# Mixture-of-experts layer, two attention layers and a block-quantised feed-forward

A Trainium2 kernel in raw Bass, and a series of changes to it. Each change is traced through the code, then its result is given.

After a setup stage, the kernel runs SLOT_TILES expert tiles and then 16 token tiles of 128 rows, each in its own software pipeline. In the token stage PE does the matmuls and transposes into the eight banks of `ps`, ACT does Tanh, Exp and most copies out of PSUM, and DVE does the mixing, softmax sums, residuals and quantisation. Each engine has its own `token_step(t)`, which works on tiles t + 1, t, t - 1 and t - 2 in a fixed sequence, with the middle trips in a hardware loop. Most buffers exist once and the PSUM banks are reused within a step. Semaphores that count finished work, such as `mt_ps`, `qk_set` and `v_set`, order the engines, and `Steps` orders dependent DVE instructions.

## The inputs

The reference program's inputs, by name, type and shape:

~~~text
x: float32 [32, 64, 256]
cond_256: float32 [32, 64]
L0_cond_rms_w: float32 [256]
L0_cond_wg_W: float32 [256, 8]
L0_cond_wg_b: float32 [8]
L0_cond_gg_W: float32 [64, 8]
L0_cond_gg_b: float32 [8]
L0_cond_W1: float32 [8, 256, 512]
L0_cond_b1: float32 [8, 512]
L0_cond_W2: float32 [8, 512, 512]
L0_cond_b2: float32 [8, 512]
L0_cond_W3: float32 [8, 512, 256]
L0_cond_b3: float32 [8, 256]
L0_attn_Wq: float32 [256, 1024]
L0_attn_bq: float32 [1024]
L0_attn_Wk: float32 [256, 1024]
L0_attn_bk: float32 [1024]
L0_attn_Wv: float32 [256, 1024]
L0_attn_bv: float32 [1024]
L0_attn_Wo: float32 [1024, 256]
L0_attn_bo: float32 [256]
L0_cond2_Wqkv: float32 [768, 256]
L0_cond2_bqkv: float32 [768]
L0_cond2_Wout: float32 [256, 256]
L0_cond2_bout: float32 [256]
L0_cond2_Wc1: float32 [256, 320]
L0_cond2_bc1: float32 [256]
L0_cond2_Wc2: float32 [16, 256]
L0_cond2_bc2: float32 [16]
L0_cond2_We1: float32 [256, 64]
L0_cond2_be1: float32 [256]
L0_cond2_We2: float32 [256, 256]
L0_cond2_be2: float32 [256]
L0_cond2_ln_g: float32 [256]
L0_cond2_ln_b: float32 [256]
L0_ffn_weight: float32 [256, 256]
L0_ffn_bias: float32 [256]
L0_ffn_delta_w: float32 [256, 8]
L0_ffn_delta_act: float32 [1]
~~~

## The kernel

This version passes the check below. Parts that the changes do not touch are left out, as marked.

~~~python
from contextlib import ExitStack
import numpy as np
import concourse.bass as bass
from concourse import mybir
F32 = mybir.dt.float32
BF16 = mybir.dt.bfloat16
I32 = mybir.dt.int32
ALU = mybir.AluOpType
ACT = mybir.ActivationFunctionType
X = mybir.AxisListType.X
P = 128
BATCH, SEQ, HID, COND = 32, 64, 256, 64
TOK = BATCH * SEQ
TT = TOK // P
KH = HID // P
EXP, MID, TOPK = 8, 512, 2
KM = MID // P
SLOT_TILES = -(-((TOPK * TOK + EXP * (P - 1)) // P) // 2) * 2
H1, D1 = 16, 64
C1 = H1 * D1 // P
H2, D2 = 16, 16
C2 = H2 * D2 // P
PAIR = 2 * D2
HALF = H1 // 2
GATE_PAD = 32
BLK = 32
NBLK = HID // BLK
LN2 = float(np.log(2.0))
FI = 0.3 * 0.7
RMS_EPS, LN_EPS, MOD_EPS = 1e-6, 1e-5, 1e-8
TINY, FP4_MAX = 1e-30, 6.0
ROUND = 1.5 * 2.0 ** 22
NEG = -3.0e38
EXPONENT = 0x7F800000
COLS = dict(rms=KH, wg=KH * EXP, b1=EXP * KM, b2=EXP * KM, bq=C1, bk=C1, bq2=C2, bk2=2 * C2, wc2=KH * H2, pe=KH * SEQ)
ROWS = dict(bo=HID, bout=HID, bffn=HID, bc2=H2, delta=1)
HALF_ROWS = dict(bv=HALF * D1, bv2=HALF * D2)
SETUP_ROWS = dict(be2=HID, ln_g=HID, ln_b=HID)
AUG = dict(cond=BATCH, gg=EXP, wc1=HID, we1=HID)
AUG_K = COND + 2
def offsets(fields):
    out, at = {}, 0
    for name, width in fields.items():
        out[name] = (at, at + width)
        at += width
    return out, at
def l2_slot(g, odd, r):
    return 8 * (g % 2) + 4 * (g // 2) + 2 * odd + r
def exists(t, n):
    return not isinstance(t, int) or 0 <= t < n
def later(t):
    return not isinstance(t, int) or t > 0
class Steps:
    def __init__(self, engine, sem, base=0):
        self.engine, self.sem, self.base, self.n = engine, sem, base, 0
    def __call__(self, instruction):
        instruction.then_inc(self.sem, 1)
        self.n += 1
        self.engine.wait_ge(self.sem, self.base + self.n)
def build(nc, t_in, out):
    ctx = ExitStack()
    with ctx:
        sb = lambda name, shape, dt=F32: ctx.enter_context(nc.sbuf_tensor(name, shape, dt))
        sem = lambda name: ctx.enter_context(nc.semaphore(name))
        dram = lambda name, shape, dt: nc.dram_tensor(name, shape, dt, kind="Internal").ap()
# ... lines 66 to 68 left out
        wk = sb("wk", [P, KH, H1 * D1])
        wv = sb("wv", [P, KH, H1 * D1])
        wo = sb("wo", [P, C1, HID])
        col_off, col_n = offsets(COLS)
# ... lines 73 to 83 left out
        before = sb("before", [P, P], BF16)
        ones = sb("ones", [P, P], BF16)
        causal = sb("causal", [P, SEQ])
        weight_of = sb("weight_of", [P, TOPK, TT])
# ... lines 88 to 105 left out
            def __init__(self, at, end):
                self.at, self.end = at, end
            def __call__(self, *shape, parts=P):
                n = int(np.prod(shape))
                assert self.at + n <= self.end
                ap = arena[0:parts, self.at:self.at + n]
                self.at += n
                if len(shape) == 2:
                    ap = ap.rearrange("p (a b) -> p a b", b=shape[1])
                if len(shape) == 3:
                    ap = ap.rearrange("p (a b c) -> p a b c", b=shape[1], c=shape[2])
                return ap
        SETUP_FROM = 3
# ... lines 119 to 155 left out
        lo_hot = r(TOPK * TT * P // 2).bitcast(BF16).rearrange("p (n q) -> p n q", q=P)
        hi_hot = r(TOPK * TT * SLOT_TILES // 2).bitcast(BF16).rearrange("p (n j) -> p n j", j=SLOT_TILES)
        hi_ids = r(TOPK * TT * SLOT_TILES).bitcast(BF16).rearrange("p (n h j) -> p n h j", h=2, j=SLOT_TILES)
        w_raw, w_delta = r(KH, HID), r(KH, NBLK)
        w_q, w_tmp, w_mag = (x_t[:, 1, n * 512:(n + 1) * 512].rearrange("p (k n) -> p k n", k=KH) for n in range(3))
        w_amax, w_scale, w_inv = r(KH, NBLK), r(KH, NBLK), r(KH, NBLK)
        srow = lambda name: setup_rows[0:BATCH, set_off[name][0]:set_off[name][1]]
        MOE_EARLY = SETUP_FROM
# ... lines 164 to 166 left out
        wout2 = r(C2, HID)
        yg = r(TOPK, HID)
        m_rows, m_t = r(HID), r(KH, P)
        q_t, k_t = r(C1, P), r(C1, P)
        v = r(2, HALF * D1)
# ... lines 172 to 186 left out
        ps = ctx.enter_context(nc.psum_tensor("ps", [P, 8, 512], F32))
# ... lines 188 to 198 left out
        ident_set = sem("ident_set")
        mask_set = sem("mask_set")
        dve_step = sem("dve_step")
        gate_ps = sem("gate_ps")
        var_set = sem("var_set")
        root_set = sem("root_set")
        expo_set = sem("expo_set")
        masks_set = sem("masks_set")
        rank_ps = sem("rank_ps")
        slots_set = sem("slots_set")
        experts_set = sem("experts_set")
        fhid_ps = sem("fhid_ps")
        fhid_set = sem("fhid_set")
        fp_ps = sem("fp_ps")
        fvar_set = sem("fvar_set")
        froot_set = sem("froot_set")
        fp_set = sem("fp_set")
        ft_ps = sem("ft_ps")
        ft_set = sem("ft_set")
        falog_ps = sem("falog_ps")
        falog_set = sem("falog_set")
        faexp_set = sem("faexp_set")
        fa_set = sem("fa_set")
        fat_ps = sem("fat_ps")
        tanh_set = sem("tanh_set")
        pow_set = sem("pow_set")
        wq_set = sem("wq_set")
        wqt_ps = sem("wqt_ps")
        setup_done = sem("setup_done")
        x_gathered = sem("x_gathered")
        xt_ps = sem("xt_ps")
        xt_set = sem("xt_set")
        l1_ps = sem("l1_ps")
        h1_set = sem("h1_set")
        h1t_ps = sem("h1t_ps")
        h1t_set = sem("h1t_set")
        l2_ps = sem("l2_ps")
        h2_set = sem("h2_set")
        h2t_ps = sem("h2t_ps")
        h2t_set = sem("h2t_set")
        y_ps = sem("y_ps")
        y_set = sem("y_set")
        y_stored = sem("y_stored")
        l2w_loaded = sem("l2w_loaded")
        y_gathered = sem("y_gathered")
        x_tile = sem("x_tile")
        m_set = sem("m_set")
        mt_ps = sem("mt_ps")
        mt_set = sem("mt_set")
        qk_ps = sem("qk_ps")
        qk_set = sem("qk_set")
        v_ps = sem("v_ps")
        vb_set = sem("vb_set")
        v_set = sem("v_set")
        s1_ps = sem("s1_ps")
        exp1_set = sem("exp1_set")
        p1_set = sem("p1_set")
        pt1_ps = sem("pt1_ps")
# ... lines 257 to 302 left out
        SMALL = 5
# ... lines 304 to 316 left out
            def expert(e):
                at = e * E_SIZE
                for name, off, k, n in (("w1", W1_AT, KH, MID), ("w2", W2_AT, KM, MID), ("w3", W3_AT, KM, HID)):
                    sp.dma_start(arena[:, at + off:at + off + k * n].rearrange("p (k n) -> p k n", n=n),
                                 t_in[name][e].rearrange("(k p) n -> p k n", p=P)).then_inc(moe_loaded, 16)
# ... lines 322 to 348 left out
        def _(pool):
            pool.memset(ident[:, :], 0.0).then_inc(ident_set, 1)
            pool.memset(causal[:, :], 1.0).then_inc(ident_set, 1)
            pool.memset(before[:, :], 1.0).then_inc(ident_set, 1)
            pool.memset(ones[:, :], 1.0).then_inc(consts_set, 1)
            for table, pattern, cm in ((iota_m8, [[0, TT], [1, EXP]], 0), (tile_start, [[P, SLOT_TILES]], 0),
                                       (iota_lo, [[1, P]], 0), (iota_hi, [[1, SLOT_TILES]], 0),
                                       (iota_row, [[0, TOPK], [1, TT]], 0), (iota_p, [[0, 1]], 1)):
                pool.iota(table, pattern=pattern, base=-EXP if table is iota_m8 else 0, channel_multiplier=cm,
                          allow_small_or_imprecise_dtypes=True).then_inc(consts_set, 1)
            pool.wait_ge(ident_set, 3)
            pool.affine_select(out=ident[:, :], in_=ident[:, :], compare_op=ALU.not_equal, fill=1.0, base=0,
# ... lines 361 to 390 left out
        def _(pe):
# ... lines 392 to 420 left out
            mm(bank(2, TT * EXP), before[:, :], maskb[:, :], start=True, stop=True)
            mm(bank(3, TT * EXP), ones[:, :], maskb[:, :], start=True, stop=True).then_inc(rank_ps, 1)
            pe.wait_ge(hot_set, 1)
            for n in range(TOPK * TT):
# ... lines 425 to 442 left out
            for b in range(4):
                last = mm(bank(b), ones_f, x_t[0:BATCH, 0, b * 512:(b + 1) * 512], start=True, stop=True)
            last.then_inc(fat_ps, 1)
            pe.wait_ge(wq_set, 1)
# ... lines 447 to 452 left out
            def turn_x(j):
                pe.wait_ge(x_gathered, 16 * (j + 1))
                for k in range(KH):
                    last = pe.transpose(ps[:, 5, k * P:(k + 1) * P], xg[:, k * P:(k + 1) * P], ident[:, :])
                last.then_inc(xt_ps, 1)
            def layer1(j):
                e = pe.value_load(tile_expert[0:1, bass.ds(j, 1)], min_val=0, max_val=EXP - 1)
                pe.wait_ge(moe_loaded, 48 * (e + 1))
                pe.wait_ge(xt_set, j + 1)
                at = e * E_SIZE + W1_AT
                for k in range(KH):
                    last = mm(bank(0), xg_t[:, k, :], flat[:, bass.ds(at + k * MID, MID)], start=k == 0, stop=k == KH - 1)
                last.then_inc(l1_ps, 1)
            def turn(src, b, ready, done, j):
                pe.wait_ge(ready, j + 1)
                for k in range(KM):
                    last = pe.transpose(ps[:, b, k * P:(k + 1) * P], src[:, k * P:(k + 1) * P], ident[:, :])
                last.then_inc(done, 1)
            def layer2(j):
                e = pe.value_load(tile_expert[0:1, bass.ds(j, 1)], min_val=0, max_val=EXP - 1)
                pe.wait_ge(h1t_set, j + 1)
                at = e * E_SIZE + W2_AT
                for k in range(KM):
                    last = mm(bank(2), h1_t[:, k, :], flat[:, bass.ds(at + k * MID, MID)], start=k == 0, stop=k == KM - 1)
                last.then_inc(l2_ps, 1)
            def layer3(j):
                e = pe.value_load(tile_expert[0:1, bass.ds(j, 1)], min_val=0, max_val=EXP - 1)
                pe.wait_ge(h2t_set, j + 1)
                if later(j):
                    pe.wait_ge(y_set, j)
                at = e * E_SIZE + W3_AT
                for k in range(KM):
                    last = mm(bank(4, HID), h2_t[:, k, :], flat[:, bass.ds(at + k * HID, HID)], start=k == 0, stop=k == KM - 1)
                last.then_inc(y_ps, 1)
            def expert_step(j):
                if exists(j, SLOT_TILES):
                    layer2(j)
                if exists(j - 1, SLOT_TILES):
                    layer3(j - 1)
                if exists(j, SLOT_TILES):
                    turn(h2, 3, h2_set, h2t_ps, j)
                if exists(j + 1, SLOT_TILES):
                    turn(h1, 1, h1_set, h1t_ps, j + 1)
                if exists(j + 2, SLOT_TILES):
                    layer1(j + 2)
                if exists(j + 3, SLOT_TILES):
                    turn_x(j + 3)
            pe.wait_ge(setup_done, 1)
            for j in range(-3, 2):
                expert_step(j)
            with pe.Fori(2, SLOT_TILES - 3) as j:
                expert_step(j)
            for j in range(SLOT_TILES - 3, SLOT_TILES + 1):
                expert_step(j)
            pe.wait_ge(w1_loaded, 16 * 4)
            pe.wait_ge(y_set, SLOT_TILES)
            def halves():
                return [(s, slice(s * SEQ, (s + 1) * SEQ)) for s in range(2)]
            def take_wait(b):
                mm(ps[:, b, 0:1], ones[:, :], ones[:, 0:1], start=True, stop=True)
            def l1_turn_m(t):
                pe.wait_ge(m_set, t + 1)
                for k in range(KH):
                    last = pe.transpose(ps[:, 0, k * P:(k + 1) * P], m_rows[:, k * P:(k + 1) * P], ident[:, :])
                last.then_inc(mt_ps, 1)
            def l1_q_or_k(t, wt):
                for n, b in enumerate((3, 0)):
                    if wt is wk:
                        pe.wait_ge(qk_set, 4 * t + n + 1)
                    elif n == 0:
                        pe.wait_ge(mt_set, t + 1)
                    for c in range(4):
                        f = (n * 4 + c) * P
                        for k in range(KH):
                            last = mm(ps[:, b, c * P:(c + 1) * P], wt[:, k, f:f + P], m_t[:, k, :],
                                      start=k == 0, stop=k == KH - 1)
                    last.then_inc(qk_ps, 1)
            def l1_v(t):
                for (s, q), b in zip(halves(), (3, 0)):
                    pe.wait_ge(qk_set, 4 * t + 3 + s)
                    for k in range(KH):
                        for r in range(2):
                            last = mm(ps[r * SEQ:(r + 1) * SEQ, b, :], m_t[:, k, q], wv[:, k, r * 512:(r + 1) * 512],
                                      start=k == 0, stop=k == KH - 1, tile_position=(0, r * SEQ))
                    last.then_inc(v_ps, 1)
            def l1_scores(t):
                pe.wait_ge(qk_set, 4 * t + 4)
                pe.wait_ge(vb_set, 2 * t + 2)
                take_wait(3)
                for g in range(2):
                    rows_ = slice(g * D1, (g + 1) * D1)
                    for cm in range(4):
                        for r in range(2):
                            c = 4 * r + cm
                            for s, q in halves():
                                last = mm(slot(S1, 8 * g + 2 * cm + r)[q, :], q_t[rows_, c, q], k_t[rows_, c, q],
                                          start=True, stop=True, tile_position=(g * D1, s * SEQ))
                last.then_inc(s1_ps, 1)
            def turn_p(p, banks, done):
                for m in range(HALF):
                    last = pe.transpose(banks[m // 4][:, m % 4 * P:(m % 4 + 1) * P],
                                        p[:, 2 * m:2 * m + 2, :], ident[:, :])
                    if m % 4 == 3:
                        last.then_inc(done, 1)
            def l1_turn_p(t):
                pe.wait_ge(p1_set, t + 1)
                if later(t):
                    pe.wait_ge(ob_set, t)
                    pe.wait_ge(x1t_set, t)
                turn_p(p1, T1, pt1_ps)
            def l1_context(t):
                pe.wait_ge(pt1_set, 2 * t + 2)
                pe.wait_ge(v_set, t + 1)
                take_wait(1)
                for r in range(2):
                    rows_ = slice(r * SEQ, (r + 1) * SEQ)
                    for cm in range(4):
                        for s, q in halves():
                            for g in range(2):
                                at, h = cm * P + s * SEQ, 2 * cm + g
                                last = mm(ps[g * D1:(g + 1) * D1, 1 + r, at:at + SEQ], v[rows_, s, h * D1:(h + 1) * D1],
                                          pt1[rows_, 4 * g + cm, q], start=True, stop=True, tile_position=(r * SEQ, g * D1))
                    last.then_inc(ctx_ps, 1)
            def l1_out(t):
                pe.wait_ge(ctx_set, 2 * t + 2)
                for c in range(C1):
                    last = mm(bank(1, HID), ctx_t[:, c, :], wo[:, c, :], start=c == 0, stop=c == C1 - 1)
                last.then_inc(o_ps, 1)
            def l1_turn_x1(t):
                pe.wait_ge(x1_set, t + 1)
                for k in range(KH):
                    last = pe.transpose(ps[:, 2, k * P:(k + 1) * P], x1[:, k * P:(k + 1) * P], ident[:, :])
                last.then_inc(x1t_ps, 1)
            def l2_qk(t):
                pe.wait_ge(x1t_set, t + 1)
                for b, wt, chunks in ((4, wq2, C2), (5, wk2, 2 * C2)):
                    for c in range(chunks):
                        for k in range(KH):
                            last = mm(ps[:, b, c * P:(c + 1) * P], wt[:, k, c * P:(c + 1) * P], x1_t[:, k, :],
                                      start=k == 0, stop=k == KH - 1)
                    last.then_inc(qk2_ps, 1)
            def l2_hidden(t):
                if later(t):
                    pe.wait_ge(a_set, t)
                for c in range(KH):
                    dst = ps[:, 6, c * P:(c + 1) * P]
                    for k in range(KH):
                        mm(dst, wc1[:, k, c * P:(c + 1) * P], x1_t[:, k, :], start=k == 0, stop=False)
                    last = mm(dst, part("wc1", AUG_K)[:, c * P:(c + 1) * P],
                              part("cond", AUG_K)[:, bass.ds(2 * t, 2)].unsqueeze(2).to_broadcast([AUG_K, 2, SEQ]),
                              start=False, stop=True)
                last.then_inc(hc_ps, 1)
            def l2_coherence_v(t):
                pe.wait_ge(hc_set, t + 1)
                wc2 = col("wc2").rearrange("p (k n) -> p k n", k=KH)
                for k in range(KH):
                    mm(ps[:, 6, HID:HID + H2], hc_t[:, k, :], wc2[:, k, :], start=k == 0, stop=k == KH - 1)
                for s, q in halves():
                    for k in range(KH):
                        for r in range(2):
                            last = mm(ps[r * SEQ:(r + 1) * SEQ, 6, s * P:(s + 1) * P], x1_t[:, k, q],
                                      wv2[:, k, r * P:(r + 1) * P], start=k == 0, stop=k == KH - 1,
                                      tile_position=(0, r * SEQ))
                last.then_inc(v2_ps, 1)
            def l2_scores(t):
                pe.wait_ge(qk2_set, 2 * t + 2)
                take_wait(4)
                for g in range(4):
                    if g >= 2:
                        pe.wait_ge(s2_part, 2 * t + g - 1)
                        take_wait(2)
                    rows_ = slice(g * PAIR, (g + 1) * PAIR)
                    for odd in range(2):
                        for r in range(2):
                            for s, q in halves():
                                last = mm(slot(S2, l2_slot(g, odd, r))[q, :], q2_t[rows_, r, q],
                                          k2_t[rows_, odd * C2 + r, q], start=True, stop=True,
                                          tile_position=(g * PAIR, s * SEQ))
                    if g < 2:
                        last.then_inc(s2_part, 1)
                last.then_inc(s2_ps, 1)
            def l2_turn_p(t):
                pe.wait_ge(p2_set, t + 1)
                pe.wait_ge(v2_set, t + 1)
                if later(t):
                    pe.wait_ge(fin_set, t)
                turn_p(p2, T2, pt2_ps)
            def l2_context(t):
                pe.wait_ge(pt2_set, 2 * t + 2)
                take_wait(4)
                for r in range(2):
                    rows_ = slice(r * SEQ, (r + 1) * SEQ)
                    for s, q in halves():
                        for odd in range(2):
                            for g in range(4):
                                last = mm(ps[g * PAIR:(g + 1) * PAIR, 4 + r, s * SEQ:(s + 1) * SEQ], v2[rows_, s, 2 * g + odd, :],
                                          pt2[rows_, l2_slot(g, odd, r) // 2, q], start=odd == 0, stop=odd == 1,
                                          tile_position=(r * SEQ, g * PAIR))
                last.then_inc(out2_ps, 1)
            def l2_out(t):
                pe.wait_ge(out2_set, t + 1)
                for c in range(C2):
                    last = mm(bank(6, HID), out2_t[:, c, :], wout2[:, c, :], start=c == 0, stop=c == C2 - 1)
                last.then_inc(a_ps, 1)
            def l2_turn_q(t):
                pe.wait_ge(xq_set, t + 1)
                for k in range(KH):
                    last = pe.transpose(ps[:, 7, k * P:(k + 1) * P], xq[:, k * P:(k + 1) * P], ident[:, :])
                last.then_inc(xqt_ps, 1)
            def l2_ffn(t):
                pe.wait_ge(xqt_set, t + 1)
                for k in range(KH):
                    last = mm(bank(7, HID), xq_t[:, k, :], wffn[:, k, :], start=k == 0, stop=k == KH - 1)
                last.then_inc(f_ps, 1)
            def token_step(t):
                l1, ahead, l2, end = exists(t, TT), exists(t + 1, TT), exists(t - 1, TT), exists(t - 2, TT)
                if l2:
                    l2_qk(t - 1)
                if end:
                    l2_turn_q(t - 2)
                if l2:
                    l2_hidden(t - 1)
                if end:
                    l2_ffn(t - 2)
                if l2:
                    l2_coherence_v(t - 1)
                    l2_scores(t - 1)
                if l1:
                    l1_turn_p(t)
                if ahead:
                    l1_turn_m(t + 1)
                    l1_q_or_k(t + 1, wq)
                if l1:
                    l1_context(t)
                if ahead:
                    l1_q_or_k(t + 1, wk)
                if l1:
                    l1_out(t)
                if l2:
                    l2_turn_p(t - 1)
                if ahead:
                    l1_v(t + 1)
                if l1:
                    l1_turn_x1(t)
                if l2:
                    l2_context(t - 1)
                    l2_out(t - 1)
                if ahead:
                    l1_scores(t + 1)
            token_step(-1)
            token_step(0)
            pe.wait_ge(l2w_loaded, 16 * 5)
            token_step(1)
            with pe.Fori(2, TT - 1) as t:
                token_step(t)
            for t in range(TT - 1, TT + 2):
                token_step(t)
        @block.scalar
        def _(act):
            f = act.activation
            act.wait_ge(xt_loaded, 16)
            for k in range(KH):
                f(sq_t[:, k, :], x_t[:, k, :], ACT.Square).then_inc(squared, 1)
            act.wait_ge(gate_ps, 1)
            act.copy(gate_t, bank(0)).then_inc(gatet_set, 1)
            act.wait_ge(var_set, 1)
            f(rstd, var, ACT.Sqrt).then_inc(root_set, 1)
            act.wait_ge(expo_set, 1)
            f(expo, expo, ACT.Exp).then_inc(expo_set, 1)
            act.wait_ge(fhid_ps, 1)
# ... lines 723 to 738 left out
            def copy_x(j):
                act.wait_ge(xt_ps, j + 1)
                act.copy(xg_t[:, :, :], ps[:, 5, 0:KH * P].rearrange("p (k q) -> p k q", k=KH)).then_inc(xt_set, 1)
            def relu(dst, b, bias, ready, done, j):
                e = act.value_load(tile_expert[0:1, bass.ds(j, 1)], min_val=0, max_val=EXP - 1)
                act.wait_ge(ready, j + 1)
                at = col_off[bias][0]
                for k in range(KM):
                    last = f(dst[:, k, :], ps[:, b, k * P:(k + 1) * P], ACT.Relu, bias=cols[:, bass.ds(e * KM + at + k, 1)])
                last.then_inc(done, 1)
            def expert_step(j):
                if exists(j, SLOT_TILES):
                    relu(h2_t, 3, "b2", h2t_ps, h2t_set, j)
                if exists(j + 1, SLOT_TILES):
                    relu(h1_t, 1, "b1", h1t_ps, h1t_set, j + 1)
                if exists(j + 3, SLOT_TILES):
                    if exists(j + 2, SLOT_TILES) and (not isinstance(j, int) or j > -3):
                        act.wait_ge(l1_ps, j + 3)
                    copy_x(j + 3)
# ... lines 758 to 763 left out
            act.wait_ge(y_ps, SLOT_TILES)
            def l1_m(t):
                act.wait_ge(mt_ps, t + 1)
                act.copy(m_t, ps[:, 0, 0:KH * P].rearrange("p (k q) -> p k q", k=KH)).then_inc(mt_set, 1)
            def l1_q_or_k(t, dst, bias, at):
                for n in range(2):
                    act.wait_ge(qk_ps, 4 * t + at + n + 1)
                    for c in range(4):
                        cc = n * 4 + c
                        last = f(dst[:, cc, :], ps[:, (3, 0)[n], c * P:(c + 1) * P], ACT.Tanh, bias=col(bias)[:, cc:cc + 1])
                    last.then_inc(qk_set, 1)
            def l1_v(t):
                act.wait_ge(vb_set, 2 * t + 2)
                f(v, v, ACT.Tanh).then_inc(v_set, 1)
            def l1_exp(t):
                act.wait_ge(s1_ps, t + 1)
                for n in range(2):
                    f(e1[:, 8 * n:8 * n + 8, :], heads(S1[n]), ACT.Exp, scale=D1 ** -0.5).then_inc(exp1_set, 1)
            def l1_pt(t):
                for n in range(2):
                    act.wait_ge(pt1_ps, 2 * t + n + 1)
                    act.copy(pt1[:, 4 * n:4 * n + 4, :], T1[n].rearrange("p (m q) -> p m q", m=4)).then_inc(pt1_set, 1)
            def l1_tanh_o(t):
                act.wait_ge(ob_set, t + 1)
                f(o_rows, o_rows, ACT.Tanh).then_inc(o_set, 1)
            def l1_x1t(t):
                act.wait_ge(x1t_ps, t + 1)
                act.copy(x1_t, ps[:, 2, 0:KH * P].rearrange("p (k q) -> p k q", k=KH)).then_inc(x1t_set, 1)
            def l2_qk(t):
                for n, (dst, b, bias) in enumerate(((q2_t, 4, "bq2"), (k2_t, 5, "bk2"))):
                    act.wait_ge(qk2_ps, 2 * t + n + 1)
                    for c in range(dst.shape[1]):
                        last = f(dst[:, c, :], ps[:, b, c * P:(c + 1) * P], ACT.Identity, bias=col(bias)[:, c:c + 1])
                    last.then_inc(qk2_set, 1)
            def l2_hc(t):
                act.wait_ge(hc_ps, t + 1)
                f(hc_t, ps[:, 6, 0:KH * P].rearrange("p (k q) -> p k q", k=KH), ACT.Tanh).then_inc(hc_set, 1)
            def l2_ez(t):
                act.wait_ge(z_set, t + 1)
                f(ez, zc, ACT.Exp, scale=-1.0).then_inc(ez_set, 1)
            def l2_exp(t):
                for n in range(2):
                    act.wait_ge(u2_set, 2 * t + n + 1)
                    h = slice(8 * n, 8 * n + 8)
                    f(u2[:, h, :], u2[:, h, :], ACT.Exp, scale=D2 ** -0.5).then_inc(exp2_set, 1)
            def l2_out2(t):
                act.wait_ge(out2_ps, t + 1)
                act.copy(out2_t, ps[:, 4:4 + C2, 0:P]).then_inc(out2_set, 1)
            def l2_xqt(t):
                act.wait_ge(xqt_ps, t + 1)
                act.copy(xq_t, ps[:, 7, 0:KH * P].rearrange("p (k q) -> p k q", k=KH)).then_inc(xqt_set, 1)
            def token_step(t):
                l1, ahead, l2, end = exists(t, TT), exists(t + 1, TT), exists(t - 1, TT), exists(t - 2, TT)
                if l1:
                    l1_exp(t)
                if l2:
                    l2_qk(t - 1)
                if end:
                    l2_xqt(t - 2)
                if l2:
                    l2_hc(t - 1)
                    l2_ez(t - 1)
                if l1:
                    l1_pt(t)
                if ahead:
                    l1_m(t + 1)
                if l2:
                    l2_exp(t - 1)
                if ahead:
                    l1_q_or_k(t + 1, q_t, "bq", 0)
                    l1_q_or_k(t + 1, k_t, "bk", 2)
                if l1:
                    l1_tanh_o(t)
                if ahead:
                    l1_v(t + 1)
                if l1:
                    l1_x1t(t)
                if l2:
                    l2_out2(t - 1)
            for t in range(-1, 2):
                token_step(t)
            with act.Fori(2, TT - 1) as t:
                token_step(t)
            for t in range(TT - 1, TT + 2):
                token_step(t)
        @block.vector
        def _(dve):
            tt, ts, stt, red = dve.tensor_tensor, dve.tensor_scalar, dve.scalar_tensor_tensor, dve.tensor_reduce
            bc = lambda ap, n: ap.unsqueeze(2).to_broadcast([ap.shape[0], ap.shape[1], n])
            step = Steps(dve, dve_step)
            def quantise(step, x, q, tmp, mag, amax, scale, inv, mult, mult_inv, blocks):
                xb = lambda ap: ap.rearrange("p (b k) -> p b k", k=BLK)
                step(red(amax, xb(x), X, ALU.max, apply_absolute_value=True))
                step(ts(amax, amax, TINY, None, ALU.max))
                step(ts(scale.bitcast(I32), amax.bitcast(I32), EXPONENT, None, ALU.bitwise_and))
                if mult_inv is None:
                    step(stt(scale, scale, 0.25, mult, ALU.mult, ALU.mult))
                else:
                    step(ts(scale, scale, 0.25, mult, ALU.mult, ALU.mult))
                step(dve.reciprocal(inv, scale))
                step(tt(xb(tmp), xb(x), bc(inv, BLK), ALU.mult))
                step(ts(tmp, tmp, FP4_MAX, -FP4_MAX, ALU.min, ALU.max))
                step(ts(mag.bitcast(I32), tmp.bitcast(I32), EXPONENT, None, ALU.bitwise_and))
                step(ts(mag, mag, 1.0, ROUND, ALU.max, ALU.mult))
# ... lines 868 to 896 left out
            dve.wait_ge(consts_set, 9)
            for c in range(TOPK):
                src = logit if c == 0 else masked
                step(red(best[c], src, X, ALU.max))
# ... lines 901 to 930 left out
            N = TOPK * TT
# ... lines 932 to 991 left out
            def copy_out(dst, b, ready, done, j):
                dve.wait_ge(ready, j + 1)
                dve.tensor_copy(dst[:, :], bank(b)).then_inc(done, 1)
            def add_b3(j):
                e = dve.value_load(tile_expert[0:1, bass.ds(j, 1)], min_val=0, max_val=EXP - 1)
                dve.wait_ge(y_ps, j + 1)
                if later(j):
                    dve.wait_ge(y_stored, 16 * j)
                tt(y[:, :], bank(4, HID), b3[:, bass.ds(e * HID, HID)], ALU.add).then_inc(y_set, 1)
            def expert_step(j):
                if exists(j, SLOT_TILES):
                    copy_out(h2, 2, l2_ps, h2_set, j)
                if exists(j - 1, SLOT_TILES):
                    add_b3(j - 1)
                if exists(j + 2, SLOT_TILES):
                    copy_out(h1, 0, l1_ps, h1_set, j + 2)
# ... lines 1008 to 1014 left out
            LOOP_STEPS = 26
            def l1_mix(t, step):
                dve.wait_ge(y_gathered, 16 * TOPK * (t + 1))
                step(ts(m_rows, yg[:, 0, :], weight_of[:, 0, bass.ds(t, 1)], None, ALU.mult))
                stt(m_rows, yg[:, 1, :], weight_of[:, 1, bass.ds(t, 1)], m_rows, ALU.mult, ALU.add).then_inc(m_set, 1)
            def l1_v(t, step):
                for s, b in enumerate((3, 0)):
                    dve.wait_ge(v_ps, 2 * t + s + 1)
                    tt(v[:, s, :], bank(b), half_row("bv"), ALU.add).then_inc(vb_set, 1)
            def l1_softmax(t, step):
                for n in range(2):
                    dve.wait_ge(exp1_set, 2 * t + n + 1)
                    h = slice(8 * n, 8 * n + 8)
                    step(tt(e1[:, h, :], e1[:, h, :], causal[:, :].unsqueeze(1).to_broadcast([P, 8, SEQ]), ALU.mult))
                step(red(z1, e1, X, ALU.add))
                step(dve.reciprocal(r1, z1))
                tt(p1, e1, bc(r1, SEQ), ALU.mult).then_inc(p1_set, 1)
            def l1_ctx(t, step):
                for n in range(2):
                    dve.wait_ge(ctx_ps, 2 * t + n + 1)
                    dve.tensor_copy(ctx_t[:, 4 * n:4 * n + 4, :], ps[:, 1 + n, :].rearrange("p (c q) -> p c q", c=4)
                                    ).then_inc(ctx_set, 1)
            def l1_bias_o(t, step):
                dve.wait_ge(o_ps, t + 1)
                tt(o_rows, bank(1, HID), row("bo"), ALU.add).then_inc(ob_set, 1)
            def l1_residual(t, step):
                dve.wait_ge(o_set, t + 1)
                dve.wait_ge(x_tile, 16 * (t + 1))
                if later(t):
                    dve.wait_ge(x1t_ps, t)
                tt(x1, x_in, o_rows, ALU.add).then_inc(x1_set, 1)
            def l2_z_v(t, step):
                dve.wait_ge(v2_ps, t + 1)
                tt(zc, ps[:, 6, HID:HID + H2], row("bc2"), ALU.add).then_inc(z_set, 1)
                for s in range(2):
                    dst = v2[:, s, :, :].rearrange("p (g o) (w d) -> p g (o w) d", o=2, w=2)[:, :, 0::3, :]
                    src = lambda ap: ap.rearrange("p (g o d) -> p g o d", o=2, d=D2)
                    last = tt(dst, src(ps[:, 6, s * P:(s + 1) * P]), src(half_row("bv2")), ALU.add)
                    if s == 0:
                        step(last)
                last.then_inc(v2_set, 1)
                if later(t):
                    dve.wait_ge(fin_set, t)
                step(tt(x1_bias, x1, row("bffn"), ALU.add))
            def l2_shift(t, step):
                dve.wait_ge(s2_ps, t + 1)
                for n in range(2):
                    step(red(mx2[:, 8 * n:8 * n + 8], heads(S2[n]), X, ALU.max))
                for n in range(2):
                    h = slice(8 * n, 8 * n + 8)
                    tt(u2[:, h, :], heads(S2[n]), bc(mx2[:, h], SEQ), ALU.subtract).then_inc(u2_set, 1)
            def l2_softmax(t, step):
                dve.wait_ge(ez_set, t + 1)
                step(ts(coh, ez, 1.0, None, ALU.add))
                step(dve.reciprocal(coh, coh))
                dve.wait_ge(exp2_set, 2 * t + 2)
                step(red(z2, u2, X, ALU.add))
                step(stt(r2, coh, MOD_EPS, z2, ALU.add, ALU.mult))
                step(dve.reciprocal(r2, r2))
                step(stt(r2, coh, 1.0 - FI, r2, ALU.mult, ALU.mult))
                tt(p2, u2, bc(r2, SEQ), ALU.mult).then_inc(p2_set, 1)
            def l2_field(t, step):
                share = field_t[:, bass.ds(t, 1), :].to_broadcast([P, 4, P])
                for n in range(2):
                    dve.wait_ge(pt2_ps, 2 * t + n + 1)
                    tt(pt2[:, 4 * n:4 * n + 4, :], T2[n].rearrange("p (m q) -> p m q", m=4), share, ALU.add
                       ).then_inc(pt2_set, 1)
            def l2_quantise(t, step):
                dve.wait_ge(a_ps, t + 1)
                tt(a_rows, bank(6, HID), row("bout"), ALU.add).then_inc(a_set, 1)
                dve.wait_ge(a_set, t + 1)
                quantise(step, a_rows, xq, q_tmp, q_mag, q_amax, q_scale, q_inv, act_inv[:, 0:1], act_inv[:, 1:2], NBLK
                         ).then_inc(xq_set, 1)
            def l2_result(t, step):
                dve.wait_ge(f_ps, t + 1)
                dve.wait_ge(stored, 16 * (t + 1))
                tt(fin, bank(7, HID), x1_bias, ALU.add).then_inc(fin_set, 1)
            def token_step(t, step):
                l1, ahead, l2, end = exists(t, TT), exists(t + 1, TT), exists(t - 1, TT), exists(t - 2, TT)
                if l1:
                    l1_softmax(t, step)
                if end:
                    l2_result(t - 2, step)
                if l2:
                    l2_z_v(t - 1, step)
                if ahead:
                    l1_mix(t + 1, step)
                if l2:
                    l2_shift(t - 1, step)
                    l2_softmax(t - 1, step)
                if l1:
                    l1_ctx(t, step)
                    l1_bias_o(t, step)
                if l2:
                    l2_field(t - 1, step)
                if l1:
                    l1_residual(t, step)
                if ahead:
                    l1_v(t + 1, step)
                if l2:
                    l2_quantise(t - 1, step)
            token_step(-1, step)
            dve.wait_ge(v2_zeroed, 1)
            token_step(0, step)
            token_step(1, step)
            with dve.Fori(2, TT - 1) as t:
                inner = Steps(dve, dve_step, step.n + LOOP_STEPS * (t - 2))
                token_step(t, inner)
                assert inner.n == LOOP_STEPS, inner.n
            step = Steps(dve, dve_step, step.n + LOOP_STEPS * (TT - 3))
            for t in range(TT - 1, TT + 2):
                token_step(t, step)
def kernel(x, cond_256, L0_cond_rms_w, L0_cond_wg_W, L0_cond_wg_b, L0_cond_gg_W, L0_cond_gg_b, L0_cond_W1, L0_cond_b1,
# ... lines 1128 to 1134 left out
    c = np.ascontiguousarray
    x2 = a(x).reshape(TOK, HID)
    chunks = lambda v, k: a(v).reshape(k, P).T
    krows = lambda m, k: a(m).reshape(k, P, -1).transpose(1, 0, 2).reshape(P, -1)
    slots = {l2_slot(g, odd, r): HALF * r + 2 * g + odd for g in range(4) for odd in range(2) for r in range(2)}
    order = [slots[j] for j in range(H2)]
    pos = np.arange(SEQ, dtype=np.float32)
# ... lines 1142 to 1145 left out
    def split_pairs(m):
        heads = a(m).reshape(-1, H2 // 2, 2, D2)
        parts = [np.zeros_like(heads), np.zeros_like(heads)]
        for odd in range(2):
            parts[odd][:, :, odd] = heads[:, :, odd]
        return np.concatenate([v.reshape(-1, HID) for v in parts], axis=1)
    cols = dict(
# ... lines 1153 to 1161 left out
    setup_rows = dict(be2=a(L0_cond2_be2), ln_g=a(L0_cond2_ln_g), ln_b=a(L0_cond2_ln_b))
    one = np.ones((1, BATCH), np.float32)
    wc1 = a(L0_cond2_Wc1)
    aug = dict(
# ... lines 1166 to 1181 left out
    t_in = {name: nc.dram_tensor(f"in_{name}", v.shape, mybir.dt.from_np(v.dtype), kind="ExternalInput").ap()
            for name, v in arrays.items()}
    out = nc.dram_tensor("out", (TOK, HID), F32, kind="ExternalOutput").ap()
# ... lines 1185 to 1188 left out
~~~

## The check

Each version is built for the chip and then run in the instruction-level simulator with its race detector on. The run must end, and the outputs must be finite and agree with the reference within bounds. A version can fail by a data race (a PSUM bank conflict among them), a semaphore race, a deadlock, NaN or inf, wrong values, a read of memory that it has not written, or a refusal by the build. The simulator fills memory that was never written with NaN and refuses most reads of bytes that still belong to an earlier tile.

## Change 1, to the kernel above

~~~diff
--- before.py
+++ after.py
@@ -15,7 +15,7 @@
 KH = HID // P
 EXP, MID, TOPK = 8, 512, 2
 KM = MID // P
-SLOT_TILES = -(-((TOPK * TOK + EXP * (P - 1)) // P) // 2) * 2
+SLOT_TILES = (TOPK * TOK + EXP * (P - 1)) // P
 H1, D1 = 16, 64
 C1 = H1 * D1 // P
 H2, D2 = 16, 16
@@ -512,6 +512,8 @@
                 mm(ps[:, b, 0:1], ones[:, :], ones[:, 0:1], start=True, stop=True)
             def l1_turn_m(t):
                 pe.wait_ge(m_set, t + 1)
+                if later(t):
+                    pe.wait_ge(exp1_set, 2 * t)
                 for k in range(KH):
                     last = pe.transpose(ps[:, 0, k * P:(k + 1) * P], m_rows[:, k * P:(k + 1) * P], ident[:, :])
                 last.then_inc(mt_ps, 1)
@@ -527,14 +529,14 @@
                             last = mm(ps[:, b, c * P:(c + 1) * P], wt[:, k, f:f + P], m_t[:, k, :],
                                       start=k == 0, stop=k == KH - 1)
                     last.then_inc(qk_ps, 1)
-            def l1_v(t):
-                for (s, q), b in zip(halves(), (3, 0)):
-                    pe.wait_ge(qk_set, 4 * t + 3 + s)
-                    for k in range(KH):
-                        for r in range(2):
-                            last = mm(ps[r * SEQ:(r + 1) * SEQ, b, :], m_t[:, k, q], wv[:, k, r * 512:(r + 1) * 512],
-                                      start=k == 0, stop=k == KH - 1, tile_position=(0, r * SEQ))
-                    last.then_inc(v_ps, 1)
+            def l1_v(t, s):
+                pe.wait_ge(qk_set, 4 * t + 3 + s)
+                for k in range(KH):
+                    for r in range(2):
+                        last = mm(ps[r * SEQ:(r + 1) * SEQ, (3, 0)[s], :], m_t[:, k, s * SEQ:(s + 1) * SEQ],
+                                  wv[:, k, r * 512:(r + 1) * 512], start=k == 0, stop=k == KH - 1,
+                                  tile_position=(0, r * SEQ))
+                last.then_inc(v_ps, 1)
             def l1_scores(t):
                 pe.wait_ge(qk_set, 4 * t + 4)
                 pe.wait_ge(vb_set, 2 * t + 2)
@@ -676,11 +678,13 @@
                     l2_ffn(t - 2)
                 if l2:
                     l2_coherence_v(t - 1)
+                if ahead:
+                    l1_turn_m(t + 1)
+                if l2:
                     l2_scores(t - 1)
                 if l1:
                     l1_turn_p(t)
                 if ahead:
-                    l1_turn_m(t + 1)
                     l1_q_or_k(t + 1, wq)
                 if l1:
                     l1_context(t)
@@ -691,11 +695,14 @@
                 if l2:
                     l2_turn_p(t - 1)
                 if ahead:
-                    l1_v(t + 1)
+                    l1_v(t + 1, 0)
+                if l2:
+                    l2_context(t - 1)
+                if ahead:
+                    l1_v(t + 1, 1)
                 if l1:
                     l1_turn_x1(t)
                 if l2:
-                    l2_context(t - 1)
                     l2_out(t - 1)
                 if ahead:
                     l1_scores(t + 1)
@@ -822,11 +829,12 @@
                     l2_xqt(t - 2)
                 if l2:
                     l2_hc(t - 1)
+                if ahead:
+                    l1_m(t + 1)
+                if l2:
                     l2_ez(t - 1)
                 if l1:
                     l1_pt(t)
-                if ahead:
-                    l1_m(t + 1)
                 if l2:
                     l2_exp(t - 1)
                 if ahead:
@@ -1091,15 +1099,14 @@
                 tt(fin, bank(7, HID), x1_bias, ALU.add).then_inc(fin_set, 1)
             def token_step(t, step):
                 l1, ahead, l2, end = exists(t, TT), exists(t + 1, TT), exists(t - 1, TT), exists(t - 2, TT)
+                if ahead:
+                    l1_mix(t + 1, step)
                 if l1:
                     l1_softmax(t, step)
                 if end:
                     l2_result(t - 2, step)
                 if l2:
                     l2_z_v(t - 1, step)
-                if ahead:
-                    l1_mix(t + 1, step)
-                if l2:
                     l2_shift(t - 1, step)
                     l2_softmax(t - 1, step)
                 if l1:
~~~

The change rounds SLOT_TILES down, moves l1_mix, l1_turn_m and l1_m earlier in their token_step orders, and splits PE's l1_v into halves around l2_context. Two things are to be checked: whether l1_exp has read S1 out of bank 0 before l1_turn_m writes there, and whether l2_context gets pt2_set without needing the second half of l1_v.

`l1_exp(t)` opens ACT's step t, reads both groups of S1 and adds one to exp1_set after each, so the count is 2(t + 1) after tile t. `l1_turn_m(t + 1)` now waits for exactly 2(t + 1) before its first transpose. The s1_ps that `l1_exp(t)` needs comes from the previous PE step. The wait can be met, and bank 0 has been read when it is rewritten.

For tile t - 1, `l2_context` waits for pt2_set at 2t. DVE's `l2_field(t - 1)` supplies it, ahead of DVE's `l1_v(t + 1)`, from the pt2_ps of PE's `l2_turn_p(t - 1)`, which precedes both halves. The second half is not needed. The halves write banks 3 and 0, `l2_context` banks 4 and 5.

`l1_mix(t + 1)` overwrites m_rows after the previous step's DVE `l1_v(t)` waited for v_ps at 2t + 2, which PE raises after `l1_turn_m(t)`; the Trainium skill's TensorE page has MATMULs complete in program order. SLOT_TILES is 5112 // 128 = 39, which covers eight experts padded by at most 127 rows each.

Verdict: it passes the check.

Result: the version passed the check.

## Change 2, on top of change 1

~~~diff
--- before.py
+++ after.py
@@ -685,6 +685,7 @@
                 if l1:
                     l1_turn_p(t)
                 if ahead:
+                    l1_turn_m(t + 1)
                     l1_q_or_k(t + 1, wq)
                 if l1:
                     l1_context(t)
@@ -842,12 +843,12 @@
                     l1_q_or_k(t + 1, k_t, "bk", 2)
                 if l1:
                     l1_tanh_o(t)
+                if l2:
+                    l2_out2(t - 1)
+                if l1:
+                    l1_x1t(t)
                 if ahead:
                     l1_v(t + 1)
-                if l1:
-                    l1_x1t(t)
-                if l2:
-                    l2_out2(t - 1)
             for t in range(-1, 2):
                 token_step(t)
             with act.Fori(2, TT - 1) as t:
~~~

The change adds an l1_turn_m(t + 1) call on PE before l1_q_or_k(t + 1, wq), and places l2_out2 and l1_x1t ahead of l1_v on ACT. Two things are to be checked: whether mt_ps counts match the waits of l1_m so that bank 0 is stable while it is read, and whether out2_ps and x1t_ps can arrive before ACT's l1_v runs.

`l1_turn_m` ends with `last.then_inc(mt_ps, 1)`, and PE now calls it twice per step for the same tile. In `token_step(-1)` l1 and l2 are false, so the two `l1_turn_m(0)` calls are adjacent. Both find m_set at 1, and `later(0)` is false, so the second waits for nothing more. The first call brings mt_ps to 1, which releases ACT's `l1_m(0)` to read `ps[:, 0, 0:KH * P]`. The second call writes those 256 columns on all 128 partitions. ACT's mt_set is awaited only afterwards, in `l1_q_or_k`, so nothing orders that write against the read. The Trainium skill's PSUM page calls two engines in one bank and quadrant a collision. From tile 1 on, `l1_m` would also pass on the surplus count, but tile 0 comes first.

On ACT, `l2_out2(t - 1)` needs `l2_context(t - 1)`, which waits for pt2_set from DVE's `l2_field`. `l1_x1t(t)` needs x1_set from `l1_residual`, fed by ACT's earlier `l1_tanh_o`. Neither awaits the v_set of tile t + 1, and the PE `l1_v(t + 1)` halves queued ahead of them wait only for qk_set, so that place holds. Bank 0 is raced in the first step.

Verdict: it fails with a data race.

Result: the version failed with a data race.

~~~text
PsumBankConflict: PSUM bank conflict (core 0): Activation READ(ps) and the earlier PE WRITE(ps) both use PSUM bank 0, partitions 0-31, and nothing orders them: the earlier instruction is PE instruction #862 and engine Activation is only synchronized with PE instructions through #860. Two engines may not access one 2048-byte PSUM bank within the same 32-partition quadrant at the same time, reads included and whether or not their bytes overlap (here partitions 0-127 on PE and 0-127 on Activation): the bank is one single-ported RAM per partition and the hardware does not arbitrate. On trn2 the NEFF runs to completion and NRT reports TRAINIUM_NC_ERROR_TYPE_PSUM_COLLISION (NRT_EXEC_COMPLETED_WITH_ERR, code 1004), a colliding read can return corrupted data and a colliding Activation or DVE write is mostly dropped; measured for every pairing of a PE write, an Activation read or write and a DVE read or write in one block, clean across quadrants and across banks. Order the two with a semaphore wait, or put them on different banks. (neuron-cc's scheduler fences such pairs, in a pass concourse does not run; Tile serializes the accesses to each PSUM bank.)
[cut]
~~~

## Change 3, to the kernel above

~~~diff
--- before.py
+++ after.py
@@ -15,7 +15,7 @@
 KH = HID // P
 EXP, MID, TOPK = 8, 512, 2
 KM = MID // P
-SLOT_TILES = -(-((TOPK * TOK + EXP * (P - 1)) // P) // 2) * 2
+SLOT_TILES = (TOPK * TOK + EXP * (P - 1)) // P
 H1, D1 = 16, 64
 C1 = H1 * D1 // P
 H2, D2 = 16, 16
@@ -512,6 +512,8 @@
                 mm(ps[:, b, 0:1], ones[:, :], ones[:, 0:1], start=True, stop=True)
             def l1_turn_m(t):
                 pe.wait_ge(m_set, t + 1)
+                if later(t):
+                    pe.wait_ge(exp1_set, 2 * t)
                 for k in range(KH):
                     last = pe.transpose(ps[:, 0, k * P:(k + 1) * P], m_rows[:, k * P:(k + 1) * P], ident[:, :])
                 last.then_inc(mt_ps, 1)
@@ -676,11 +678,13 @@
                     l2_ffn(t - 2)
                 if l2:
                     l2_coherence_v(t - 1)
+                if ahead:
+                    l1_turn_m(t + 1)
+                if l2:
                     l2_scores(t - 1)
                 if l1:
                     l1_turn_p(t)
                 if ahead:
-                    l1_turn_m(t + 1)
                     l1_q_or_k(t + 1, wq)
                 if l1:
                     l1_context(t)
@@ -822,11 +826,12 @@
                     l2_xqt(t - 2)
                 if l2:
                     l2_hc(t - 1)
+                if ahead:
+                    l1_m(t + 1)
+                if l2:
                     l2_ez(t - 1)
                 if l1:
                     l1_pt(t)
-                if ahead:
-                    l1_m(t + 1)
                 if l2:
                     l2_exp(t - 1)
                 if ahead:
@@ -834,12 +839,12 @@
                     l1_q_or_k(t + 1, k_t, "bk", 2)
                 if l1:
                     l1_tanh_o(t)
+                if l1:
+                    l1_x1t(t)
+                if l2:
+                    l2_out2(t - 1)
                 if ahead:
                     l1_v(t + 1)
-                if l1:
-                    l1_x1t(t)
-                if l2:
-                    l2_out2(t - 1)
             for t in range(-1, 2):
                 token_step(t)
             with act.Fori(2, TT - 1) as t:
~~~

The change rounds SLOT_TILES down, moves l1_turn_m and l1_m earlier behind a new exp1_set wait, and puts l1_x1t and l2_out2 before l1_v on ACT. Two things are to be checked: whether x1t_ps and out2_ps can arrive without ACT's l1_v having run, and whether m_set reaches l1_turn_m's count from l1_mix without needing PE work placed after l1_turn_m.

x1t_ps comes from PE's `l1_turn_x1(t)`, which waits for x1_set from DVE's `l1_residual(t)`. That needs o_set from `l1_tanh_o(t)`, ahead of `l1_x1t(t)` on ACT. out2_ps comes from `l2_context(t - 1)`, which waits for pt2_set from DVE's `l2_field(t - 1)`, placed before DVE's `l1_v(t + 1)`. PE's `l1_v(t + 1)`, queued ahead of both, waits only for qk_set from ACT's earlier k call. v_set for tile t + 1 is awaited in `l1_context(t + 1)`, one step later. Both counts therefore arrive without ACT's `l1_v(t + 1)`.

m_set is raised by `l1_mix(t + 1)`. Before it, DVE runs `l1_softmax(t)` on exp1_set, `l2_result(t - 2)` on f_ps and `l2_z_v(t - 1)` on v2_ps. PE's `l2_ffn(t - 2)` and `l2_coherence_v(t - 1)` precede `l1_turn_m(t + 1)`, and the expert rows come from a stage PE closed at `pe.wait_ge(y_set, SLOT_TILES)`. The two calls PE now runs later feed `l2_shift` and `l1_pt`, and DVE's `l2_shift` stands behind `l1_mix`. No later PE work is needed.

The wait for exp1_set at 2(t + 1), met by `l1_exp(t)` on s1_ps from the previous PE step, also has S1 read before bank 0 is rewritten.

Verdict: it passes the check.

Result: the version passed the check.
